# A change to a kernel

A Trainium2 kernel in raw Bass. Each change is traced through the code before it is run; then its result is given, and at the end why.

## The inputs

From the reference program:

~~~python
kernel_name = 'mk_adj_preln_d1_adj_r2_7eca2c'
_drawn_inputs = setup_inputs
def setup_inputs(seed: int=0):
    np.random.seed(seed)
    _w = jnp.asarray
    def _rec_inputs():
        import jax
        import jax.numpy as jnp
        _gk = jax.random.key(seed)
        x = -0.0002928 + 1 * jax.random.normal(jax.random.fold_in(_gk, 1), (8, 1024, 256), jnp.float32)
        _a = jax.random.bernoulli(jax.random.fold_in(_gk, 2), 0.00390625, (1024, 1024))
        _af = _a.astype(jnp.float32)
        adj = _af
        return (x, adj)
    x, adj = _rec_inputs()
    def _L0_gnn_setup():
        import jax, jax.numpy as jnp
        import numpy as np
        B, N, D, H = (4, 1024, 256, 8)
        HD = D // H
        key = jax.random.key(seed)
        ks = jax.random.split(key, 10)
        x = jax.random.normal(ks[0], (B, N, D), dtype=jnp.float32)
        adj = (jax.random.uniform(ks[1], (N, N)) < 0.1).astype(jnp.float32)
        s = 1.0 / np.sqrt(D)
        Wq = jax.random.normal(ks[2], (D, D), dtype=jnp.float32) * s
        Wk = jax.random.normal(ks[3], (D, D), dtype=jnp.float32) * s
        Wv = jax.random.normal(ks[4], (D, D), dtype=jnp.float32) * s
        Wo = jax.random.normal(ks[5], (D, D), dtype=jnp.float32) * s
        bq = jnp.zeros((D,), jnp.float32)
        bk = jnp.zeros((D,), jnp.float32)
        bv = jnp.zeros((D,), jnp.float32)
        bo = jnp.zeros((D,), jnp.float32)
        return {'x': x, 'adj': adj, 'Wq': Wq, 'bq': bq, 'Wk': Wk, 'bk': bk, 'Wv': Wv, 'bv': bv, 'Wo': Wo, 'bo': bo}
    _L0_gnn_all = _L0_gnn_setup()
    _L0_gnn_in = {k: v for k, v in _L0_gnn_all.items() if k in ('Wq', 'bq', 'Wk', 'bk', 'Wv', 'bv', 'Wo', 'bo')}
    del _L0_gnn_all
    return {'x': x, 'adj': adj, 'L0_gnn_Wq': _L0_gnn_in['Wq'], 'L0_gnn_bq': _L0_gnn_in['bq'], 'L0_gnn_Wk': _L0_gnn_in['Wk'], 'L0_gnn_bk': _L0_gnn_in['bk'], 'L0_gnn_Wv': _L0_gnn_in['Wv'], 'L0_gnn_bv': _L0_gnn_in['bv'], 'L0_gnn_Wo': _L0_gnn_in['Wo'], 'L0_gnn_bo': _L0_gnn_in['bo']}
def setup_inputs(seed=0):
    import zlib
    import numpy as np
    out = dict(_drawn_inputs(seed))
    spreads = {'L0_gnn_bq': (0.0, 0.664),
     'L0_gnn_bk': (0.0, 0.8),
     'L0_gnn_bv': (0.0, 0.1),
     'L0_gnn_bo': (0.0, 0.1)}
    factors = {}
    for name, (base, spread) in spreads.items():
        noise = np.random.default_rng([zlib.crc32(name.encode()), seed]).standard_normal(out[name].shape)
        drawn = base * np.exp(spread * noise) if base else spread * noise
        out[name] = jnp.asarray(drawn.astype(out[name].dtype))
    for name, factor in factors.items():
        out[name] = (out[name] * factor).astype(out[name].dtype)
    return out
~~~

## The kernel

This version passes the check below. Lines that stand in the diff are not repeated here, as marked.

~~~python
from contextlib import ExitStack
import concourse.bass as bass
from concourse import mybir
F32 = mybir.dt.float32
F32R = mybir.dt.float32r
ALU = mybir.AluOpType
ACT = mybir.ActivationFunctionType
P = 128
DMA = 16
def graph_attention(nc, x, adj, Wq, bq, Wk, bk, Wv, bv, Wo, bo, out):
    B, N, D = x.shape
    HD = 32
    HG = P // HD
    G = D // P
    TILES = N // P
    QH = 512
    HALVES = N // QH
    QT = QH // P
    CHUNKS = G * HALVES
    CU = HG * QT
    U = CHUNKS * CU
    QUARTERS = N // 256
    AHEAD = 5
    RING = 8
    HEADS = U // QT
    SCALE = -float(HD) ** -0.5
    REP = 2 * HG * DMA
    PREP = [("q", 1, (1, 3), 0), ("s", 3, (5,), -1), ("k", (1, 0), (7, 9), 0), ("o", (1, 0), (11, 12), -1),
# ... lines 29 to 42 stand in the diff
           "o": {(0, 0): 1, (0, 1): 2, (1, 0): 3, (1, 1): 4}}
    OPERANDS_FOR_CHUNK = [3, 4, 7, 8]
    def nth(b, what, arg):
        if what in "qk":
            return 8 * b + NTH["qk"][(what, arg)]
        return 4 * b + NTH[what][arg]
    def prep_at(s, first, last):
        return [(w, a, n, at.index(s), len(at)) for w, a, at, n in PREP
                if s in at and not (first and n < 0 or last and n > 0)]
    def prep_out_at(s, first, last):
        return [(w, a, n) for w, a, n, i, count in prep_at(s - 1, first, last) if i == count - 1]
    AFTER = [(w, a) for w, a, _, n in PREP if n < 0]
    def wait_for(eng, semaphore, count, apart=False):
        if isinstance(count, int) and count <= 0:
            return
        eng.wait_ge(semaphore, count)
        if apart:
            eng.sem_inc(wait_passed, 1)
    with ExitStack() as ctx:
        def sb(name, shape, dt=F32):
            return ctx.enter_context(nc.sbuf_tensor(name, shape, dt))
        def ps(name, shape):
            return ctx.enter_context(nc.psum_tensor(name, shape, F32))
        def sem(name):
            return ctx.enter_context(nc.semaphore(name))
        mask = sb("mask", [P, TILES, N])
        k4 = [sb(f"k4_{g}", [P, HG, N], F32R) for g in range(G)]
        q4 = [sb(f"q4_{i}", [P, HG, QH], F32R) for i in range(2)]
        split = sb("split", [P, 2, QH], F32R)
        v_sb = [sb(f"v_{g}", [P, TILES, P]) for g in range(G)]
        ring = sb("ring", [P, RING, N])
        probs_t = sb("probs_t", [P, 2, TILES, QH])
        parts_sb = sb("parts_sb", [P, HG, QH])
        adder = sb("adder", [P, HD])
        xh = sb("xh", [P, QUARTERS, 2, D])
        h_t = sb("h_t", [P, G, N])
        attn_t = sb("attn_t", [P, HALVES + 1, QH])
        res = sb("res", [P, 2, 2, D])
        wq_sb, wk_sb, wv_sb, wo_sb = (sb(n, [P, G, D]) for n in ("wq_sb", "wk_sb", "wv_sb", "wo_sb"))
        bq_sb, bk_sb = sb("bq_sb", [P, G]), sb("bk_sb", [P, G])
        bv_sb, bo_sb = sb("bv_sb", [P, D]), sb("bo_sb", [P, D])
        ident = sb("ident", [P, P])
        rowmin, rowsum, rowinv = (sb(n, [P, RING]) for n in ("rowmin", "rowsum", "rowinv"))
        stats = sb("stats", [P, QUARTERS, 2, 6])
        moments = sb("moments", [P, QUARTERS, 2, 2])
        var_eps, rstd = (sb(n, [P, QUARTERS, 2]) for n in ("var_eps", "rstd"))
        minus_half = sb("minus_half", [P, 2])
        scores = [ps(f"scores_{i}", [P, N]) for i in range(2)]
# ... lines 91 to 99 stand in the diff
        ident_zeroed, ident_ready = sem("ident_zeroed"), sem("ident_ready")
        adder_ready = sem("adder_ready")
        half_ready, mask_ready, wq_scaled = sem("half_ready"), sem("mask_ready"), sem("wq_scaled")
        bn_done, aggr_done, var_ready, rstd_ready = (sem(n) for n in ("bn_done", "aggr_done", "var_ready", "rstd_ready"))
        xn_ready = sem("xn_ready")
        product = {"h": sem("h_product"), "qk": sem("qk_product"), "v": sem("v_product"), "o": sem("o_product"),
                   "s": sem("s_product")}
# ... lines 107 to 112 stand in the diff
        exp_ready = sem("exp_ready")
        inv_ready = sem("inv_ready")
        probs_ready = sem("probs_ready")
        block_ready = [sem(f"block_ready_{i}") for i in range(2)]
        block_taken = [sem(f"block_taken_{i}") for i in range(2)]
        half_used = [sem(f"half_used_{i}") for i in range(2)]
        parts_taken = sem("parts_taken")
        attn_ready = sem("attn_ready")
        wait_passed = sem("wait_passed")
        def unit(u):
# ... lines 123 to 128 stand in the diff
                ts = eng.tensor_scalar(xh[:, q, t, :], xh[:, q, t, :], moments[:, q, t, 0:1], rstd[:, q, t:t + 1],
                                       ALU.subtract, ALU.mult)
            ts.then_inc(xn_ready, 1)
# ... lines 132 to 151 stand in the diff
            def load_res(b, half):
                for p in range(2):
                    wait_for(sp, y_stored[p], DMA * (2 * b + half), apart=True)
                    sp.dma_start(res[:, p, :, :], quarter_view(x, b, 2 * half + p)).then_inc(res_loaded[p], DMA)
            def store_y(b, half, p):
                wait_for(sp, y_ready, nth(b, "o", (half, p)), apart=True)
# ... lines 158 to 171 stand in the diff
                    for q in range(QUARTERS):
                        load_x(b + 1, q)
                spread(b, "k", (1, 0))
                if not first:
                    store_y(b - 1, 1, 0)
                spread(b, "k", (1, 1))
                spread(b, "q", 2)
                if not first:
                    store_y(b - 1, 1, 1)
                load_res(b, 0)
# ... lines 182 to 189 stand in the diff
            batch(0, first=True)
            with sp.Fori(1, B - 1) as b:
                batch(b)
            batch(B - 1, last=True)
            store_y(B - 1, 1, 0)
            store_y(B - 1, 1, 1)
            for p in range(2):
# ... lines 197 to 233 stand in the diff
            def prep_bank_free(b, what, arg):
                free = {"h": h_ready, "q": split_ready, "k": split_ready, "v": v_ready, "o": y_ready,
                        "s": attn_ready}[what]
                wait_for(pe, free, nth(b, what, arg))
# ... lines 238 to 244 stand in the diff
                                   k4[g][:, j, n * QH:(n + 1) * QH], start=True, stop=True)
                mm.then_inc(scores_ready, 1)
            def transposes(b, u):
                wait_for(pe, probs_ready, U * b + u + 1)
                for i in (1, 0):
                    wait_for(pe, block_taken[i], U * b + u)
                    for t in range(QT):
                        at = (i * QT + t) * P
                        mm = pe.transpose(block_t[i][:, t * P:(t + 1) * P], ring[:, u % RING, at:at + P], ident[:, :])
                    mm.then_inc(block_ready[i], 1)
            def attend(b, n, i):
                g, half, j, _ = unit(QT * n)
                wait_for(pe, block_taken[i], U * b + QT * (n + 1))
                if i == 0:
                    wait_for(pe, v_ready, nth(b, "v", (g, 1)))
                    wait_for(pe, parts_taken, HEADS * b + n)
                for t in range(QT):
                    mm = pe.matmul(parts[t * HD:(t + 1) * HD, :], v_sb[g][:, i * QT + t, j * HD:(j + 1) * HD],
                                   probs_t[:, j % 2, i * QT + t, :], start=(i == 0), stop=(i == 1))
# ... lines 264 to 278 stand in the diff
                score(0, u)
            def batch(b, first=False, last=False):
                before = (0, *FIRST[-1]) if first else (b - 1, "o", (0, 1))
                for s in range(U):
                    if s + AHEAD < U:
                        score(b, s + AHEAD)
                    elif not last:
                        score(b + 1, s + AHEAD - U)
                    transposes(b, s)
                    if s % QT in (0, 2):
                        if s >= QT:
                            attend(b, s // QT - 1, s % QT // 2)
                        elif not first:
                            attend(b - 1, HEADS - 1, s % QT // 2)
                    for what, arg, n, i, count in prep_at(s, first, last):
                        if i == 0:
                            prep_bank_free(*before)
                        prep_product(b + n, what, arg, i, count)
                        before = b + n, what, arg
            batch(0, first=True)
            with pe.Fori(1, B - 1) as b:
                batch(b)
            batch(B - 1, last=True)
            attend(B - 1, HEADS - 1, 0)
            attend(B - 1, HEADS - 1, 1)
            before = (B - 1, "o", (0, 1))
            for what, arg in AFTER:
                prep_bank_free(*before)
                prep_product(B - 1, what, arg)
                before = B - 1, what, arg
        @block.vector
        def _(dve):
            def norm_step(b, q, step):
                if step < 2:
                    if step == 0:
                        wait_for(dve, x_loaded[q], DMA * (b + 1))
                    bn = dve.bn_stats(stats[:, q, step, :], xh[:, q, step, :])
                    if step == 1:
                        bn.then_inc(bn_done, 1)
                elif step == 2:
                    wait_for(dve, bn_done, nth(b, "h", q), apart=True)
                    for t in range(2):
                        aggr = dve.bn_aggr(moments[:, q, t, :], stats[:, q, t, :])
                    aggr.then_inc(aggr_done, 1)
# ... lines 323 to 335 stand in the diff
                    wait_for(dve, product["v"], nth(b, what, arg))
# ... lines 337 to 352 stand in the diff
                dve.tensor_tensor_reduce(ring[:, slot, :], scores[u % 2][:, :], mask[:, half * QT + qt, :], 1.0, 3.4e38,
                                         ALU.add, ALU.min, rowmin[:, slot:slot + 1]).then_inc(masked_ready, 1)
            def invert_sum(b, u):
                wait_for(dve, exp_ready, U * b + u + 1)
                slot = u % RING
                dve.reciprocal(rowinv[:, slot:slot + 1], rowsum[:, slot:slot + 1]).then_inc(inv_ready, 1)
            def take_block(b, u):
                g, half, j, qt = unit(u)
                wait_for(dve, block_ready[0], U * b + u + 1)
                if u % QT == 0:
# ... lines 363 to 381 stand in the diff
                invert_sum(0, u)
            def batch(b, first=False, last=False):
                for s in range(U):
                    busy = prep_out_at(s, first, last)
                    for what, arg, n in busy:
                        if what in "vo":
                            prep_out(b + n, what, arg)
                    if s + AHEAD < U:
                        mask_and_min(b, s + AHEAD)
                    elif not last:
                        mask_and_min(b + 1, s + AHEAD - U)
                    take_block(b, s)
                    if s + AHEAD - 1 < U:
                        invert_sum(b, s + AHEAD - 1)
                    elif not last:
                        invert_sum(b + 1, s + AHEAD - 1 - U)
                    for what, arg, n in busy:
                        if what in "qk":
                            prep_out(b + n, what, arg)
                    if not last:
                        for q, steps in enumerate(NORM):
                            if s in steps:
                                norm_step(b + 1, q, steps.index(s))
            batch(0, first=True)
            with dve.Fori(1, B - 1) as b:
                batch(b)
            batch(B - 1, last=True)
            for what, arg in AFTER:
# ... lines 410 to 429 stand in the diff
                act.activation(ring[:, slot, :], ring[:, slot, :], ACT.Exp, bias=rowmin[:, slot:slot + 1], scale=-1.0,
                               accum_out=rowsum[:, slot:slot + 1]).then_inc(exp_ready, 1)
            def take_block(b, u):
                g, half, j, qt = unit(u)
                wait_for(act, block_ready[1], U * b + u + 1)
                if u % QT == 0:
                    wait_for(act, half_used[1], HEADS * b + u // QT - 1)
                act.copy(probs_t[:, j % 2, QT:TILES, qt * P:(qt + 1) * P],
                         block_t[1][:, :].rearrange("p (t n) -> p t n", n=P)).then_inc(block_taken[1], 1)
            def take_parts(b, n):
                wait_for(act, half_used[1], HEADS * b + n + 1)
# ... lines 441 to 453 stand in the diff
                for s in range(U):
                    for what, arg, n in prep_out_at(s, first, last):
                        prep_out(b + n, what, arg)
                    if s % QT == QT - 1:
                        if s >= QT:
                            take_parts(b, s // QT - 1)
                        elif not first:
                            take_parts(b - 1, HEADS - 1)
                    take_block(b, s)
                    if s + AHEAD < U:
                        exponential(b, s + AHEAD)
                    elif not last:
                        exponential(b + 1, s + AHEAD - U)
            batch(0, first=True)
            with act.Fori(1, B - 1) as b:
                batch(b)
            batch(B - 1, last=True)
            take_parts(B - 1, HEADS - 1)
            for what, arg in AFTER:
                prep_out(B - 1, what, arg)
        @block.gpsimd
        def _(pool):
            def root(b, q):
                wait_for(pool, var_ready, nth(b, "h", q))
                pool.tensor_tensor(rstd[:, q, :], var_eps[:, q, :], minus_half[:, :], ALU.pow).then_inc(rstd_ready, 1)
            def divide(b, u):
                wait_for(pool, inv_ready, U * b + u + 1, apart=True)
                slot = u % RING
                pool.tensor_scalar(ring[:, slot, :], ring[:, slot, :], rowinv[:, slot:slot + 1], 1.0,
                                   ALU.mult, ALU.mult).then_inc(probs_ready, 1)
            def bias_res(b, half):
                for p in range(2):
# ... lines 486 to 494 stand in the diff
            pool.affine_select(out=ident[:, :], in_=ident[:, :], compare_op=ALU.not_equal, fill=1.0, base=0,
                               pattern=[[-1, P]], channel_multiplier=1).then_inc(ident_ready, 1)
            pool.wait_ge(ident_ready, 1)
            for t in range(HG):
                add = pool.tensor_copy(adder[t * HD:(t + 1) * HD, :], ident[t * HD:(t + 1) * HD, t * HD:(t + 1) * HD])
            add.then_inc(adder_ready, 1)
            pool.wait_ge(adder_ready, 1)
            pool.wait_ge(half_ready, 1)
            for q in range(QUARTERS):
                root(0, q)
# ... lines 505 to 511 stand in the diff
                    for q, steps in enumerate(NORM):
                        if u == steps[-1] + AHEAD - 1 and not last:
                            root(b + 1, q)
                            normalise_x(pool, b + 1, q)
                    if u == QT and not first:
                        bias_res(b - 1, 1)
                    if u == 2 * CU:
                        bias_res(b, 0)
            batch(0, first=True)
            with pool.Fori(1, B - 1) as b:
                batch(b)
            batch(B - 1, last=True)
            bias_res(B - 1, 1)
_INS = ["x", "adj", "L0_gnn_Wq", "L0_gnn_bq", "L0_gnn_Wk", "L0_gnn_bk", "L0_gnn_Wv", "L0_gnn_bv", "L0_gnn_Wo", "L0_gnn_bo"]
def kernel(**inputs):
    import numpy as _np
    import concourse.bacc as _bacc
    from concourse import mybir as _mybir
    from concourse.bass_utils import run_bass_kernel_spmd as _run
    nc = _bacc.Bacc("TRN2", target_bir_lowering=False, num_devices=1)
    arrays, args = {}, []
    for name in _INS:
        a = _np.ascontiguousarray(inputs[name])
        arrays[f"in_{name}_dram"] = a
        args.append(nc.dram_tensor(f"in_{name}_dram", a.shape, _mybir.dt.from_np(a.dtype), kind="ExternalInput").ap())
    shape = arrays["in_x_dram"].shape
    args.append(nc.dram_tensor("out_0_dram", shape, _mybir.dt.float32, kind="ExternalOutput").ap())
    graph_attention(nc, *args)
    r = _run(nc, [arrays], core_ids=[0])
    return r.results[0]["out_0_dram"]
~~~

## The check

Each version is built for the chip and then run in the instruction-level simulator with its race detector on. The run must end, and the outputs must be finite and agree with the reference within bounds. A version can fail by a data race, a semaphore race, a deadlock, NaN or inf, wrong values, a read of memory that it has not written, or a refusal by the build. The simulator fills memory that was never written with NaN and refuses most reads of bytes that still belong to an earlier tile.

## Change 1, to the kernel above

~~~diff
--- before.py
+++ after.py
@@ -29,14 +29,15 @@
             ("k", (1, 1), (13, 15), 0), ("q", 2, (17, 19), 0), ("s", 0, (21,), 0), ("o", (1, 1), (22, 23), -1),
             ("v", (1, 0), (24, 25), 0), ("q", 3, (27, 29), 0), ("v", (1, 1), (31, 33), 0),
             ("h", 0, (34,), 1), ("h", 1, (35,), 1), ("s", 1, (36,), 0), ("h", 2, (37,), 1), ("h", 3, (38,), 1),
-            ("k", (0, 0), (39, 40), 1), ("v", (0, 0), (42, 43), 1), ("k", (0, 1), (44, 45), 1),
-            ("v", (0, 1), (47, 48), 1), ("q", 0, (49, 51), 1), ("s", 2, (53,), 0), ("o", (0, 0), (55, 57), 0),
+            ("k", (0, 0), (39, 40), 1), ("v", (0, 0), (42, 43), 1), ("q", 0, (44, 45), 1),
+            ("v", (0, 1), (47, 48), 1), ("k", (0, 1), (49, 51), 1), ("s", 2, (53,), 0), ("o", (0, 0), (55, 57), 0),
             ("o", (0, 1), (59, 61), 0)]
-    FIRST = [("h", 0), ("h", 1), ("h", 2), ("h", 3), ("k", (0, 0)), ("k", (0, 1)),
-             ("v", (0, 0)), ("v", (0, 1)), ("q", 0)]
+    FIRST = [("h", 0), ("h", 1), ("k", (0, 0)), ("q", 0), ("h", 2), ("h", 3), ("k", (0, 1)),
+             ("v", (0, 0)), ("v", (0, 1))]
+    FIRST_SPLIT = {("k", (0, 0)): RING - 3, ("q", 0): RING - 2, ("k", (0, 1)): RING - 1}
     NORM = [(11, 13, 14, 15), (17, 18, 19, 21), (22, 23, 25, 27), (28, 29, 31, 32)]
     NTH = {"h": {q: q + 1 for q in range(QUARTERS)},
-           "qk": {("k", (0, 0)): 1, ("k", (0, 1)): 2, ("q", 0): 3, ("q", 1): 4, ("k", (1, 0)): 5, ("k", (1, 1)): 6,
+           "qk": {("k", (0, 0)): 1, ("q", 0): 2, ("k", (0, 1)): 3, ("q", 1): 4, ("k", (1, 0)): 5, ("k", (1, 1)): 6,
                   ("q", 2): 7, ("q", 3): 8},
            "s": {c: c + 1 for c in range(CHUNKS)},
            "v": {(0, 0): 1, (0, 1): 2, (1, 0): 3, (1, 1): 4},
@@ -91,9 +92,10 @@
         block_t = [ps(f"block_t_{i}", [P, QT * P]) for i in range(2)]
         parts = ps("parts", [P, QH])
         prep = ps("prep", [P, QH])
+        first_banks = [prep, block_t[0], block_t[1], parts]
         adj_loaded = [sem(f"adj_loaded_{i}") for i in range(TILES)]
         wk_loaded, wq_loaded, wv_loaded, wo_loaded = (sem(f"w{n}_loaded") for n in "kqvo")
-        biases_loaded = sem("biases_loaded")
+        qk_biases_loaded, vo_biases_loaded = sem("qk_biases_loaded"), sem("vo_biases_loaded")
         x_loaded = [sem(f"x_loaded_{i}") for i in range(QUARTERS)]
         res_loaded = [sem(f"res_loaded_{i}") for i in range(2)]
         y_stored = [sem(f"y_stored_{i}") for i in range(2)]
@@ -107,6 +109,7 @@
         h_ready, hi_ready, split_ready, v_ready, y_ready = (
             sem(n) for n in ("h_ready", "hi_ready", "split_ready", "v_ready", "y_ready"))
         spread_done = sem("spread_done")
+        first_spread = [sem(f"first_spread_{j}") for j in range(HG)]
         res_biased = sem("res_biased")
         scores_ready = sem("scores_ready")
         masked_ready = sem("masked_ready")
@@ -123,6 +126,14 @@
             return u // (HALVES * CU), u // CU % HALVES, u // QT % HG, u % QT
         def quarter_view(t, b, q):
             return t[b, q * 256:(q + 1) * 256, :].rearrange("(t p) d -> p t d", p=P)
+        def is_first(b, what, arg):
+            return isinstance(b, int) and b == 0 and (what, arg) in FIRST_SPLIT
+        def split_for(b, what, arg):
+            if is_first(b, what, arg):
+                return ring[:, FIRST_SPLIT[(what, arg)], :].rearrange("p (t n) -> p t n", n=QH).bitcast(F32R)
+            return split[:, :, :]
+        def spreads_before(b, what, arg):
+            return REP * (nth(b, what, arg) - 1 - len(FIRST_SPLIT))
         def normalise_x(eng, b, q):
             wait_for(eng, rstd_ready, nth(b, "h", q), apart=True)
             for t in range(2):
@@ -132,20 +143,22 @@
         block = ctx.enter_context(nc.Block())
         @block.sync
         def _(sp):
+            def spread_head(b, what, arg, j, done):
+                rows = split_for(b, what, arg)[j * HD:(j + 1) * HD, :, :].bitcast(F32)
+                for r in range(2):
+                    if what == "k":
+                        dst = k4[arg[0]][r * 2 * HD:(r + 1) * 2 * HD, j, arg[1] * QH:(arg[1] + 1) * QH]
+                        src = rows[:, r, :].unsqueeze(1).broadcast_to([HD, 2, QH])
+                    else:
+                        dst = q4[arg % 2][r * 2 * HD:(r + 1) * 2 * HD, j, :]
+                        src = rows
+                    sp.dma_start(dst.bitcast(F32), src).then_inc(done, DMA)
             def spread(b, what, arg):
                 wait_for(sp, split_ready, nth(b, what, arg), apart=True)
                 back = CU * (arg - 1) if what == "q" else HALVES * CU * (arg[0] - 1)
                 wait_for(sp, scores_ready, U * b + back, apart=True)
                 for j in range(HG):
-                    rows = split[j * HD:(j + 1) * HD, :, :].bitcast(F32)
-                    for r in range(2):
-                        if what == "k":
-                            dst = k4[arg[0]][r * 2 * HD:(r + 1) * 2 * HD, j, arg[1] * QH:(arg[1] + 1) * QH]
-                            src = rows[:, r, :].unsqueeze(1).broadcast_to([HD, 2, QH])
-                        else:
-                            dst = q4[arg % 2][r * 2 * HD:(r + 1) * 2 * HD, j, :]
-                            src = rows
-                        sp.dma_start(dst.bitcast(F32), src).then_inc(spread_done, DMA)
+                    spread_head(b, what, arg, j, spread_done)
             def load_x(b, q):
                 wait_for(sp, product["h"], nth(b - 1, "h", q), apart=True)
                 sp.dma_start(xh[:, q, :, :], quarter_view(x, b, q)).then_inc(x_loaded[q], DMA)
@@ -158,14 +171,25 @@
                 sp.dma_start(quarter_view(out, b, 2 * half + p), res[:, p, :, :]).then_inc(y_stored[p], DMA)
             for q in range(QUARTERS):
                 load_x(0, q)
+            def load_weights(w, t, loaded):
+                sp.dma_start(t[:, :, :], w.rearrange("(c p) n -> p c n", p=P)).then_inc(loaded, DMA)
+            load_weights(Wk, wk_sb, wk_loaded)
+            load_weights(Wq, wq_sb, wq_loaded)
             for v, t in ((bq, bq_sb), (bk, bk_sb)):
                 sp.dma_start(t[:, :], v.rearrange("(g p) -> p g", p=P),
-                             allow_slow_non_contiguous=True).then_inc(biases_loaded, DMA)
+                             allow_slow_non_contiguous=True).then_inc(qk_biases_loaded, DMA)
+            load_weights(Wv, wv_sb, wv_loaded)
             for v, t in ((bv, bv_sb), (bo, bo_sb)):
-                sp.dma_start(t[:, :], v.partition_broadcast(P)).then_inc(biases_loaded, DMA)
-            for what, arg in FIRST:
-                if what in "qk":
-                    spread(0, what, arg)
+                sp.dma_start(t[:, :], v.partition_broadcast(P)).then_inc(vo_biases_loaded, DMA)
+            for i in range(TILES):
+                sp.dma_start(mask[:, i, :], adj[i * P:(i + 1) * P, :]).then_inc(adj_loaded[i], DMA)
+            load_weights(Wo, wo_sb, wo_loaded)
+            for heads in ((0, 1), (2, 3)):
+                for what, arg in FIRST_SPLIT:
+                    if heads[0] == 0:
+                        wait_for(sp, split_ready, nth(0, what, arg))
+                    for j in heads:
+                        spread_head(0, what, arg, j, first_spread[j])
             def batch(b, first=False, last=False):
                 spread(b, "q", 1)
                 if not last:
@@ -182,8 +206,8 @@
                 spread(b, "q", 3)
                 if not last:
                     spread(b + 1, "k", (0, 0))
+                    spread(b + 1, "q", 0)
                     spread(b + 1, "k", (0, 1))
-                    spread(b + 1, "q", 0)
                 store_y(b, 0, 0)
                 store_y(b, 0, 1)
                 load_res(b, 1)
@@ -197,37 +221,37 @@
                 sp.wait_ge(y_stored[p], DMA * 2 * B)
         @block.tensor
         def _(pe):
-            def prep_product(b, what, arg, i=0, count=1):
+            def prep_product(b, what, arg, i=0, count=1, bank=prep):
                 if what == "h":
                     wait_for(pe, xn_ready, nth(b, "h", arg))
                     for c in range(G):
                         for t in range(2):
-                            mm = pe.transpose(prep[:, (2 * c + t) * P:(2 * c + t + 1) * P],
+                            mm = pe.transpose(bank[:, (2 * c + t) * P:(2 * c + t + 1) * P],
                                               xh[:, arg, t, c * P:(c + 1) * P], ident[:, :])
                 elif what in "qk":
                     g, half = divmod(arg, HALVES) if what == "q" else arg
                     w = wq_sb if what == "q" else wk_sb
                     for c in range(i * G // count, (i + 1) * G // count):
-                        mm = pe.matmul(prep[:, :], w[:, c, g * P:(g + 1) * P], h_t[:, c, half * QH:(half + 1) * QH],
+                        mm = pe.matmul(bank[:, :], w[:, c, g * P:(g + 1) * P], h_t[:, c, half * QH:(half + 1) * QH],
                                        start=(c == 0), stop=(c == G - 1))
                 elif what == "v":
                     g, half = arg
                     for t in range(i * QT // count, (i + 1) * QT // count):
                         at = half * QH + t * P
                         for c in range(G):
-                            mm = pe.matmul(prep[:, t * P:(t + 1) * P], h_t[:, c, at:at + P],
+                            mm = pe.matmul(bank[:, t * P:(t + 1) * P], h_t[:, c, at:at + P],
                                            wv_sb[:, c, g * P:(g + 1) * P], start=(c == 0), stop=(c == G - 1))
                 elif what == "s":
                     wait_for(pe, parts_taken, HEADS * b + HG * (arg + 1))
                     for j in range(HG):
-                        mm = pe.matmul(prep[j * HD:(j + 1) * HD, :], adder[:, :], parts_sb[:, j, :], start=True, stop=True)
+                        mm = pe.matmul(bank[j * HD:(j + 1) * HD, :], adder[:, :], parts_sb[:, j, :], start=True, stop=True)
                 else:
                     half, pair = arg
                     wait_for(pe, attn_ready, nth(b, "s", HALVES + half))
                     for t in range(i * 2 // count, (i + 1) * 2 // count):
                         at = (2 * pair + t) * P
                         for g in range(G):
-                            mm = pe.matmul(prep[:, t * D:(t + 1) * D], attn_t[:, half if g == 0 else HALVES, at:at + P],
+                            mm = pe.matmul(bank[:, t * D:(t + 1) * D], attn_t[:, half if g == 0 else HALVES, at:at + P],
                                            wo_sb[:, g, :], start=(g == 0), stop=(g == G - 1))
                 if i == count - 1:
                     mm.then_inc(product["qk" if what in "qk" else what], 1)
@@ -238,7 +262,9 @@
             def score(b, u):
                 g, half, j, qt = unit(u)
                 if u % CU == 0:
-                    wait_for(pe, spread_done, REP * (8 * b + OPERANDS_FOR_CHUNK[u // CU]))
+                    wait_for(pe, spread_done, REP * (8 * b + OPERANDS_FOR_CHUNK[u // CU] - len(FIRST_SPLIT)))
+                if isinstance(b, int) and b == 0 and u < CU and qt == 0:
+                    pe.wait_ge(first_spread[j], 2 * len(FIRST_SPLIT) * DMA)
                 wait_for(pe, masked_ready, U * b + u - 1)
                 for n in range(N // QH):
                     mm = pe.matmul(scores[u % 2][:, n * QH:(n + 1) * QH], q4[half][:, j, qt * P:(qt + 1) * P],
@@ -264,15 +290,17 @@
                 mm.then_inc(half_used[i], 1)
             pe.wait_ge(ident_ready, 1)
             for n, (what, arg) in enumerate(FIRST):
-                if n > 0:
-                    prep_bank_free(0, *FIRST[n - 1])
+                if n >= len(first_banks):
+                    prep_bank_free(0, *FIRST[n - len(first_banks)])
+                if what != "h":
+                    pe.wait_ge(h_ready, QUARTERS // HALVES * (2 if arg in ((0, 1),) else 1))
                 if (what, arg) == ("k", (0, 0)):
                     pe.wait_ge(wk_loaded, DMA)
                 if (what, arg) == ("v", (0, 0)):
                     pe.wait_ge(wv_loaded, DMA)
                 if (what, arg) == ("q", 0):
                     pe.wait_ge(wq_scaled, 1)
-                prep_product(0, what, arg)
+                prep_product(0, what, arg, bank=first_banks[n % len(first_banks)])
             pe.wait_ge(wo_loaded, DMA)
             pe.wait_ge(adder_ready, 1)
             for u in range(AHEAD):
@@ -323,13 +351,14 @@
                 else:
                     wait_for(dve, aggr_done, nth(b, "h", q))
                     dve.tensor_scalar(var_eps[:, q, :], moments[:, q, :, 1], 1e-5, None, ALU.add).then_inc(var_ready, 1)
-            def prep_out(b, what, arg):
+            def prep_out(b, what, arg, bank=prep):
                 if what in "qk":
                     g = arg // HALVES if what == "q" else arg[0]
                     wait_for(dve, hi_ready, nth(b, what, arg))
-                    dve.scalar_tensor_tensor(out=split[:, 1, :], in0=prep[:, :],
+                    parts_of = split_for(b, what, arg)
+                    dve.scalar_tensor_tensor(out=parts_of[:, 1, :], in0=bank[:, :],
                                              scalar=(bq_sb if what == "q" else bk_sb)[:, g:g + 1],
-                                             in1=split[:, 0, :].bitcast(F32),
+                                             in1=parts_of[:, 0, :].bitcast(F32),
                                              op0=ALU.add, op1=ALU.subtract).then_inc(split_ready, 1)
                 elif what == "v":
                     g, half = arg
@@ -337,16 +366,19 @@
                     wait_for(dve, half_used[1], HEADS * b + HEADS // G * (g - 1))
                     bias = bv_sb[:, g * P:(g + 1) * P].unsqueeze(1).broadcast_to([P, QT, P])
                     dve.tensor_tensor(v_sb[g][:, half * QT:(half + 1) * QT, :],
-                                      prep[:, :].rearrange("p (t n) -> p t n", n=P), bias, ALU.add).then_inc(v_ready, 1)
+                                      bank[:, :].rearrange("p (t n) -> p t n", n=P), bias, ALU.add).then_inc(v_ready, 1)
                 elif what == "o":
                     half, pair = arg
                     wait_for(dve, product["o"], nth(b, what, arg))
                     wait_for(dve, res_biased, nth(b, what, arg))
-                    dve.tensor_tensor(res[:, pair, :, :], prep[:, :].rearrange("p (t n) -> p t n", n=D),
+                    dve.tensor_tensor(res[:, pair, :, :], bank[:, :].rearrange("p (t n) -> p t n", n=D),
                                       res[:, pair, :, :], ALU.add).then_inc(y_ready, 1)
             def mask_and_min(b, u):
                 g, half, j, qt = unit(u)
                 dve.wait_ge(mask_ready, half * QT + qt + 1)
+                if isinstance(b, int) and b == 0 and u == RING - len(FIRST_SPLIT):
+                    for done in first_spread:
+                        dve.wait_ge(done, 2 * len(FIRST_SPLIT) * DMA)
                 wait_for(dve, block_ready[1], U * b + u + 1 - RING)
                 wait_for(dve, scores_ready, U * b + u + 1, apart=True)
                 slot = u % RING
@@ -363,19 +395,21 @@
                     wait_for(dve, half_used[0], HEADS * b + u // QT - 1)
                 dve.tensor_copy(probs_t[:, j % 2, 0:QT, qt * P:(qt + 1) * P],
                                 block_t[0][:, :].rearrange("p (t n) -> p t n", n=P)).then_inc(block_taken[0], 1)
-            for q in range(QUARTERS):
-                for step in range(4):
-                    norm_step(0, q, step)
-                if q > 0:
-                    normalise_x(dve, 0, q - 1)
-            normalise_x(dve, 0, QUARTERS - 1)
-            dve.wait_ge(wq_loaded, DMA)
-            dve.wait_ge(biases_loaded, 4 * DMA)
-            dve.tensor_scalar(bq_sb[:, :], bq_sb[:, :], SCALE, None, ALU.mult)
-            dve.tensor_scalar(wq_sb[:, :, :], wq_sb[:, :, :], SCALE, None, ALU.mult).then_inc(wq_scaled, 1)
+            for pair in ((0, 1), (2, 3)):
+                for q in pair:
+                    for step in range(4):
+                        norm_step(0, q, step)
+                for q in pair:
+                    normalise_x(dve, 0, q)
+                if pair[0] == 0:
+                    dve.wait_ge(wq_loaded, DMA)
+                    dve.wait_ge(qk_biases_loaded, 2 * DMA)
+                    dve.tensor_scalar(bq_sb[:, :], bq_sb[:, :], SCALE, None, ALU.mult)
+                    dve.tensor_scalar(wq_sb[:, :, :], wq_sb[:, :, :], SCALE, None, ALU.mult).then_inc(wq_scaled, 1)
             dve.wait_ge(wq_scaled, 1)
-            for what, arg in FIRST:
-                prep_out(0, what, arg)
+            dve.wait_ge(vo_biases_loaded, 2 * DMA)
+            for n, (what, arg) in enumerate(FIRST):
+                prep_out(0, what, arg, first_banks[n % len(first_banks)])
             for u in range(AHEAD):
                 mask_and_min(0, u)
             for u in range(AHEAD - 1):
@@ -410,20 +444,20 @@
                 prep_out(B - 1, what, arg)
         @block.scalar
         def _(act):
-            def prep_out(b, what, arg):
+            def prep_out(b, what, arg, bank=prep):
                 if what == "h":
                     wait_for(act, product["h"], nth(b, what, arg))
-                    act.activation(h_t[:, :, arg * 256:(arg + 1) * 256], prep[:, :].rearrange("p (c n) -> p c n", c=G),
+                    act.activation(h_t[:, :, arg * 256:(arg + 1) * 256], bank[:, :].rearrange("p (c n) -> p c n", c=G),
                                    ACT.Relu).then_inc(h_ready, 1)
                 elif what in "qk":
                     g = arg // HALVES if what == "q" else arg[0]
                     wait_for(act, product["qk"], nth(b, what, arg))
-                    wait_for(act, spread_done, REP * (nth(b, what, arg) - 1))
-                    act.activation(split[:, 0, :], prep[:, :], ACT.Identity,
+                    wait_for(act, spread_done, spreads_before(b, what, arg))
+                    act.activation(split_for(b, what, arg)[:, 0, :], bank[:, :], ACT.Identity,
                                    bias=(bq_sb if what == "q" else bk_sb)[:, g:g + 1]).then_inc(hi_ready, 1)
                 elif what == "s":
                     wait_for(act, product["s"], nth(b, what, arg))
-                    act.copy(attn_t[:, min(arg, HALVES), :], prep[:, :]).then_inc(attn_ready, 1)
+                    act.copy(attn_t[:, min(arg, HALVES), :], bank[:, :]).then_inc(attn_ready, 1)
             def exponential(b, u):
                 wait_for(act, masked_ready, U * b + u + 1)
                 slot = u % RING
@@ -441,13 +475,12 @@
                 if n % HG == 0:
                     wait_for(act, product["s"], CHUNKS * b + n // HG)
                 act.copy(parts_sb[:, n % HG, :], parts[:, :]).then_inc(parts_taken, 1)
-            for i in range(TILES):
-                act.dma_start(mask[:, i, :], adj[i * P:(i + 1) * P, :]).then_inc(adj_loaded[i], DMA)
             for n, (what, arg) in enumerate(FIRST):
-                if n == QUARTERS:
-                    act.wait_ge(biases_loaded, 4 * DMA)
+                if what == "k":
+                    act.wait_ge(qk_biases_loaded, 2 * DMA)
+                if what == "q":
                     act.wait_ge(wq_scaled, 1)
-                prep_out(0, what, arg)
+                prep_out(0, what, arg, first_banks[n % len(first_banks)])
             for u in range(AHEAD):
                 exponential(0, u)
             def batch(b, first=False, last=False):
@@ -486,9 +519,6 @@
                     wait_for(pool, res_loaded[p], DMA * (2 * b + half + 1))
                     bias = bo_sb[:, :].unsqueeze(1).broadcast_to([P, 2, D])
                     pool.tensor_tensor(res[:, p, :, :], res[:, p, :, :], bias, ALU.add).then_inc(res_biased, 1)
-            for w, t, loaded in ((Wk, wk_sb, wk_loaded), (Wq, wq_sb, wq_loaded), (Wv, wv_sb, wv_loaded),
-                                 (Wo, wo_sb, wo_loaded)):
-                pool.dma_start(t[:, :, :], w.rearrange("(c p) n -> p c n", p=P)).then_inc(loaded, DMA)
             pool.memset(minus_half[:, :], -0.5).then_inc(half_ready, 1)
             pool.memset(ident[:, :], 0.0).then_inc(ident_zeroed, 1)
             pool.wait_ge(ident_zeroed, 1)
@@ -505,7 +535,7 @@
             for i in range(TILES):
                 pool.wait_ge(adj_loaded[i], DMA)
                 pool.tensor_scalar(mask[:, i, :], mask[:, i, :], -1.0, -1e9, ALU.add, ALU.mult).then_inc(mask_ready, 1)
-            pool.wait_ge(biases_loaded, 4 * DMA)
+            pool.wait_ge(vo_biases_loaded, 2 * DMA)
             def batch(b, first=False, last=False):
                 for u in range(U):
                     divide(b, u)
~~~

### Trace

1. Hunks in diff order.
 - PREP swaps the slots of ("q", 0) and ("k", (0, 1)). FIRST is reordered, FIRST_SPLIT maps three operands to ring slots 5, 6, 7, and NTH "qk" is renumbered.
 - `first_banks` = prep, block_t[0], block_t[1], parts. The bias semaphore is split in two, and four `first_spread` semaphores are added.
 - `is_first`, `split_for` and `spreads_before` are new.
 - SP gets `spread_head`, the weight loads, the mask loads and a new first spread loop. The steady spread order becomes k00, q0, k01.
 - PE gets a `bank` argument, a smaller `spread_done` count, a `first_spread` wait, and new prologue waits.
 - DVE gets `bank`, `split_for`, a guard at u == 5, and pairwise normalisation.
 - ACT gets `bank`, `spreads_before` and new bias waits. Its mask DMAs go, as do Pool's weight DMAs.

2. Is the numbering consistent? FIRST runs h0, h1, k00, q0, h2, h3, k01, v00, v01, so its qk order is k00, q0, k01, which are 1, 2, 3. Within a batch PREP runs q1 (1,3), k10 (7,9), k11 (13,15), q2 (17,19), q3 (27,29), then for b+1 k00 (39,40), q0 (44,45), k01 (49,51). Those are 4 to 8, then 9, 10, 11 at b = 0, which equals 8(b+1) plus 1, 2, 3. The numbers match on PE, ACT, DVE and SP, whose steady spread order was swapped as well. PREP stays in step order: v01 at 48, k01 at 49, s2 at 53.

3. PSUM banks in the prologue. By n % 4: h0 prep, h1 bt0, k00 bt1, q0 parts, h2 prep, h3 bt0, k01 bt1, v00 parts, v01 prep. From n = 4, `prep_bank_free(0, *FIRST[n - len(first_banks)])` gives: h2 waits h_ready 1, h3 waits h_ready 2, k01 waits split_ready 1, v00 waits split_ready 2, v01 waits h_ready 3. A q/k bank is read by ACT and then by DVE; DVE waits hi_ready, so split_ready covers both reads. The Trainium skill's PSUM page says two engines on one bank and quadrant collide; every reuse here follows the last reader.

4. Can the main loop overwrite a bank too early? `transposes(0, 0)` has `wait_for(pe, block_taken[i], 0)`, which emits nothing. bt0's last prologue reader is ACT for h3; k01 on PE waited h_ready 2*2 = 4. bt1's last readers are ACT and DVE for k01; `score(0, 0)` waited first_spread[0] ≥ 96, which includes k01's DMAs, issued after split_ready 3. parts was read by DVE for v00; `attend(0, 0, 0)` waits v_ready 2. prep was read for v01; `before = (0, *FIRST[-1])` makes q1 wait v_ready 2. All four are ordered.

5. h_t before use: `2 if arg in ((0, 1),) else 1` times 2. k00, q0 and v00 wait 2, which is columns 0 to 511; k01 and v01 wait 4. For q0, arg 0 is not (0, 1), so 2, and its half is 0. These match the columns read.

6. The ring as split storage. Each slot is 1024 fp32, viewed as 2 x 512, the shape of split. ACT writes row 0, DVE row 1 after hi_ready, and SP reads after split_ready n. Who overwrites slots 5 to 7 first? `mask_and_min(0, u)` for u = 0 to 4 uses slots 0 to 4. At u = 5, `u == RING - len(FIRST_SPLIT)` makes DVE wait for all four first_spread at 96 before it writes; 6 and 7 come later on DVE, while exponential and divide follow masked_ready. Each first_spread[j] gets 3 operands x 2 DMAs x 16 = 96, its entire total, so no partial sum can meet the wait. That satisfies the DMA page's rule that only the full count means landed.

7. Does each head have its operands? u = 0, 4, 8, 12 have qt 0 and j 0 to 3; each waits first_spread[j]. Chunk 1 at u = 16 needs k4[0], already covered by those waits, and q1: `REP*(4 - 3)` = 128, q1's eight DMAs. Chunk 2 waits REP*4 (q1, k10, k11, q2). Batch 1 chunk 0 waits REP*8: the five plus k00, q0, k01. No first_spread increment is included in spread_done, consistent with the subtraction.

8. The split buffer. `spreads_before(0, q1)` = REP*0, skipped; split has no earlier user, as the first three went to the ring. k10 waits REP*1. For b = 1, k00 waits REP*(9-1-3) = 5 spreads, right. Each ACT write waits for the previous spread, so one spread at a time is in flight and the counts on spread_done are unambiguous. Inside Fori b is no int, so `is_first` is false there.

9. Swapped steady spreads: q0 for b+1 waits scores_ready U(b+1) - 16, i.e. chunk 2 finished with q4[0]. That is U*b+48, and score 47 is issued at s = 42, before q0's prep. k01 waits U(b+1) - 32. ACT at s = 52 waits q0's spread, which needs nothing later. score(b+1, 0) at s = 59 follows k01's output at 52. No cycle appears.

10. Prologue cycles. DVE's first pair needs x and Pool's roots 0 and 1; Pool waits only ident, half and var_ready. Then DVE waits wq_loaded and qk biases, which SP issues without a wait. The second pair needs no PE output. PE's k01 wait on split_ready 1 needs DVE to finish the second pair, then ACT's k00, already possible from h_ready 2. SP issues masks and Wo before it blocks on split_ready. The chain ends.

11. Biases and weights. ACT's k00 reads bk_sb after 2*DMA on qk_biases; bk is not scaled. q0 waits wq_scaled on ACT and PE, and DVE also waits it. v on DVE and bias_res on Pool wait vo_biases 2*DMA. Wv, Wk and Wo keep their PE waits. The lines of normalise_x partly left out keep their printed rstd_ready wait.

12. Legality: `rearrange`, slicing and same-size `bitcast` are forms used elsewhere; the ACT and DVE outputs stay in SBUF at 4-byte dtypes. PSUM allocation is unchanged at eight banks. Five semaphores are a small growth.

13. Weighing: every counted wait reaches a value its producers supply, and no access is left unordered. The riskiest new access is DVE's write of ring slot 5 over rows that SP still spreads; `dve.wait_ge(done, 2 * len(FIRST_SPLIT) * DMA)` closes it. The forecast is a pass.

Verdict before the run: it passes the check (chance of passing: 87 in 100).

### Result

The version passed the check.

## Why change 1 passed

A near version failed with a data race:

~~~text
RaceCondition: Single-core race (core 0)
READ(h_t) without proper synchronization with prior op WRITE(h_t) which is Activation instruction #2, but this READ is only synchronized with Activation instructions through #1.
Prior Instruction I-6756 : ACT Activation wait:S[h_product]>=2 out=[dt.float32@h_t_set+256:[[2048, 128], [1024, 2], [1, 256]]] in=[dt.float32@block_t_0_set:[[512, 128], [1, 512]], 0, 1, 0] func=ActivationFunctionType.Relu  update:S[h_ready]++1
[cut]
~~~

From that version to this one (the hunks that bear on the fault; 6 others are left out):

~~~diff
--- before.py
+++ after.py
@@ -30,13 +30,13 @@
             ("v", (1, 0), (24, 25), 0), ("q", 3, (27, 29), 0), ("v", (1, 1), (31, 33), 0),
             ("h", 0, (34,), 1), ("h", 1, (35,), 1), ("s", 1, (36,), 0), ("h", 2, (37,), 1), ("h", 3, (38,), 1),
-            ("k", (0, 0), (39, 40), 1), ("v", (0, 0), (42, 43), 1), ("k", (0, 1), (44, 45), 1),
-            ("v", (0, 1), (47, 48), 1), ("q", 0, (49, 51), 1), ("s", 2, (53,), 0), ("o", (0, 0), (55, 57), 0),
+            ("k", (0, 0), (39, 40), 1), ("v", (0, 0), (42, 43), 1), ("q", 0, (44, 45), 1),
+            ("v", (0, 1), (47, 48), 1), ("k", (0, 1), (49, 51), 1), ("s", 2, (53,), 0), ("o", (0, 0), (55, 57), 0),
             ("o", (0, 1), (59, 61), 0)]
-    FIRST = [("h", 0), ("h", 1), ("h", 2), ("h", 3), ("k", (0, 0)), ("k", (0, 1)), ("q", 0),
+    FIRST = [("h", 0), ("h", 1), ("k", (0, 0)), ("q", 0), ("h", 2), ("h", 3), ("k", (0, 1)),
              ("v", (0, 0)), ("v", (0, 1))]
-    FIRST_SPLIT = {("k", (0, 0)): RING - 3, ("k", (0, 1)): RING - 2, ("q", 0): RING - 1}
+    FIRST_SPLIT = {("k", (0, 0)): RING - 3, ("q", 0): RING - 2, ("k", (0, 1)): RING - 1}
     NORM = [(11, 13, 14, 15), (17, 18, 19, 21), (22, 23, 25, 27), (28, 29, 31, 32)]
     NTH = {"h": {q: q + 1 for q in range(QUARTERS)},
-           "qk": {("k", (0, 0)): 1, ("k", (0, 1)): 2, ("q", 0): 3, ("q", 1): 4, ("k", (1, 0)): 5, ("k", (1, 1)): 6,
+           "qk": {("k", (0, 0)): 1, ("q", 0): 2, ("k", (0, 1)): 3, ("q", 1): 4, ("k", (1, 0)): 5, ("k", (1, 1)): 6,
                   ("q", 2): 7, ("q", 3): 8},
            "s": {c: c + 1 for c in range(CHUNKS)},
@@ -293,4 +293,6 @@
                 if n >= len(first_banks):
                     prep_bank_free(0, *FIRST[n - len(first_banks)])
+                if what != "h":
+                    pe.wait_ge(h_ready, QUARTERS // HALVES * (2 if arg in ((0, 1),) else 1))
                 if (what, arg) == ("k", (0, 0)):
                     pe.wait_ge(wk_loaded, DMA)
~~~

The near version broke at `h_t`, as the message says. With four `first_banks`, the bank wait `prep_bank_free(0, *FIRST[n - len(first_banks)])` no longer implies that `h_t` is filled. The old kernel had one bank: `prep_bank_free(0, *FIRST[n - 1])` made the first k product wait for h3, so h_ready 4, and protected every later read.

In the near version FIRST began h0, h1, h2, h3, k00. k00 sat at n = 4 and waited only for h0, h_ready 1. It reads columns 0 to 511, which ACT writes in two Relu steps.

The message agrees: the prior write is I-6756, ACT waiting `S[h_product]>=2` and writing `h_t_set+256`, which is h1. The READ is "only synchronized with Activation instructions through #1". The reading instruction is cut; k00 is likely.

In this version k00 is at n = 2 and has no bank wait at all, so the added `pe.wait_ge(h_ready, QUARTERS // HALVES * (2 if arg in ((0, 1),) else 1))` alone orders it: 2 for k00, q0 and v00, 4 for k01 and v01.

The deciding rule comes from the code and the message: a read must be ordered after its last writer, here PE's read of `h_t` by a wait reaching the `h_ready` count of ACT's last write. The Trainium skill's page "Trainium Architecture — The Big Picture" says that the engines run in parallel and synchronize only through semaphores; on a chip the near version could read stale `h_t` (not run).

The trace in hindsight. The forecast was right. Step 5 decided it: it counts the `h_ready` wait against the columns read, 2 for 0 to 511 and 4 for k01 and v01, though step 13 named ring slot 5 as the riskiest access instead.

Step 10 is false in "Pool waits only ident, half and var_ready": Pool also waits `ident_zeroed` and `adder_ready` before `root`. Pool itself increments both, so no cycle follows. Step 11 is false in "normalise_x partly left out": the kernel and the diff together print its whole body.

The remaining counts recompute: 96 per `first_spread`, REP 128, `spreads_before` 0, 1 and 5 times REP, and eight PSUM banks. The pass settles the doubts about bank reuse, ring slots 5 to 7 and the prologue cycle for the simulator only.

To carry over. When a prologue goes from one PSUM bank to several, recheck each consumer whose input was ordered only through the bank-free wait: here the wait must reach the count of the last ACT write of `h_t` that the product reads.
